# A change to a kernel

A Trainium2 kernel in raw Bass. Each change is traced through the code before it is run; then its result is given, and at the end why.

## The inputs

The reference program's inputs, by name, type and shape:

~~~text
dense_ctx: float32 [2048, 16]
ids: int32 [2048, 40]
tbl_0: float32 [1000, 32]
tbl_1: float32 [12500, 32]
tbl_2: float32 [1250, 32]
tbl_3: float32 [1250, 32]
tbl_4: float32 [12500, 32]
tbl_5: float32 [125000, 32]
tbl_6: float32 [125000, 32]
tbl_7: float32 [125000, 32]
tbl_8: float32 [12500, 32]
tbl_9: float32 [1250, 32]
tbl_10: float32 [1000, 32]
tbl_11: float32 [12500, 32]
tbl_12: float32 [12500, 32]
tbl_13: float32 [12500, 32]
tbl_14: float32 [125000, 32]
tbl_15: float32 [125000, 32]
tbl_16: float32 [1250, 32]
tbl_17: float32 [125000, 32]
tbl_18: float32 [12500, 32]
tbl_19: float32 [12500, 32]
tbl_20: float32 [12500, 32]
tbl_21: float32 [12500, 32]
tbl_22: float32 [1250, 32]
tbl_23: float32 [1250, 32]
tbl_24: float32 [1000, 32]
tbl_25: float32 [12500, 32]
tbl_26: float32 [12500, 32]
tbl_27: float32 [1250, 32]
tbl_28: float32 [1250, 32]
tbl_29: float32 [12500, 32]
tbl_30: float32 [1000, 32]
tbl_31: float32 [12500, 32]
tbl_32: float32 [12500, 32]
tbl_33: float32 [12500, 32]
tbl_34: float32 [1000, 32]
tbl_35: float32 [12500, 32]
tbl_36: float32 [1250, 32]
tbl_37: float32 [1250, 32]
tbl_38: float32 [1000, 32]
tbl_39: float32 [1000, 32]
W_top1: float32 [796, 512]
b_top1: float32 [512]
W_top2: float32 [512, 256]
b_top2: float32 [256]
W_top3: float32 [256, 1]
L0_rec_bilinear_matrices: float32 [780, 32, 32]
~~~

## The kernel

This version passes the check below. Parts that the changes do not touch are left out, as marked.

~~~python
import numpy as np
import concourse.bass as bass
import concourse.mybir as mybir
from contextlib import ExitStack
F32 = mybir.dt.float32
F16 = mybir.dt.float16
BF16 = mybir.dt.bfloat16
I32 = mybir.dt.int32
ALU = mybir.AluOpType
ACT = mybir.ActivationFunctionType
P = 128
FIELDS, DIM = 40, 32
BATCH, DENSE = 2048, 16
H1, H2 = 512, 256
CF = P // DIM
CHUNKS = FIELDS // CF
PAIRS = FIELDS * (FIELDS - 1) // 2
ROWS = [256, 512, 512, 512, 256]
OFF = [sum(ROWS[:o]) for o in range(len(ROWS))]
BLOCKS = len(ROWS)
NB = max(ROWS)
SUBS = NB // P
assert sum(ROWS) == BATCH
CHUNK_OF_STEP = [CHUNKS - 1 - c for c in range(CHUNKS)]
def units_of(a):
    twin = [(a, a)] if a % 2 == 0 else []
    across = [(a, J) for J in range(CHUNKS - 1, a, -1)]
    return across + twin if a else twin + across
UNITS = [u for a in CHUNK_OF_STEP for u in units_of(a)]
NU = len(UNITS)
FIRST_UNIT = {c: UNITS.index(units_of(a)[0]) for c, a in enumerate(CHUNK_OF_STEP) if units_of(a)}
UPT = 8
ZT = (NU + UPT - 1) // UPT
DENSE_SLOT = UPT - 1
assert NU % UPT < UPT and NU % UPT and DENSE == CF * CF
def slot_runs():
    runs = []
    for t in range(ZT):
        ks = range(t * UPT, min(NU, (t + 1) * UPT))
        for a in CHUNK_OF_STEP:
            js = [UNITS[k][1] for k in ks if UNITS[k][0] == a]
            first = min([k for k in ks if UNITS[k][0] == a], default=0) - t * UPT
            if a in js:
                runs.append((t, a, a, a, first))
                js.remove(a)
                first += 1
            if js:
                runs.append((t, a, min(js), max(js), first))
    return runs
RUNS = slot_runs()
SLOT = {(a, J): slot + J - lo for _, a, lo, hi, slot in RUNS for J in range(lo, hi + 1)}
assert len(SLOT) == NU
CYCLES, FIRST_CYCLE = [], []
for _o in range(BLOCKS):
    _k = 0
    FIRST_CYCLE.append(len(CYCLES))
    while _k < NU:
        _ks = [_k]
        while (len(_ks) * ROWS[_o] < NB and _ks[-1] + 1 < NU and (_ks[-1] + 1) % UPT
               and UNITS[_ks[-1] + 1][0] == UNITS[_k][0]):
            _ks.append(_ks[-1] + 1)
        CYCLES.append((_o, _ks))
        _k += len(_ks)
G = len(CYCLES)
FIRST_CYCLE.append(G)
CYCLE_OF = {(o, k): g for g, (o, ks) in enumerate(CYCLES) for k in ks}
def pair(i, j):
    return i * (FIELDS - 1) - i * (i - 1) // 2 + (j - i - 1)
W_WIDTH = [P * len(units_of(a)) for a in CHUNK_OF_STEP]
W_START = [sum(W_WIDTH[:c]) for c in range(CHUNKS)]
W_COLS = sum(W_WIDTH)
def w_col(a, J):
    return W_START[CHUNK_OF_STEP.index(a)] + P * (J - a - (a % 2))
def back_pairs(a):
    return [(CF - 1 - f, CF - 1 - g, pair(CF * (a + 1) + f, CF * (a + 1) + g))
            for f in range(CF) for g in range(f + 1, CF)]
W_LOADS = [0 if a == CHUNKS - 1 else CF + (len(back_pairs(a)) if a % 2 == 0 else 0) for a in CHUNK_OF_STEP]
W1_LOADS = []
for _t, _a, _lo, _hi, _slot in RUNS:
    for _i in range(CF * _a, CF * _a + CF):
        _j = max(CF * _lo, _i + 1)
        if _j < CF * _hi + CF:
            W1_LOADS.append((_t, DIM * (_i - CF * _a) + CF * _slot + _j - CF * _lo, pair(_i, _j), CF * _hi + CF - _j))
    if _lo == _a:
        for _r, _q, _p in back_pairs(_a):
            W1_LOADS.append((_t, DIM * _r + CF * _slot + _q, _p, 1))
for _r in range(CF):
# ... lines 88 to 100 stand in the diff
MISC_AT = {g: [] for g in range(-1, G)}
def depth(job):
    return KC if job[0] == "look" else MLP_DEPTH[job[2]]
def place(jobs, first, last):
    weight = {job: 3 * NB if job[0] == "look" else 4 * ROWS[job[1]] for job in jobs}
    total = sum(weight[job] * depth(job) for job in jobs)
    done = 0
    for job in jobs:
        JOBS.append(job)
        for i in range(depth(job)):
            MISC_AT[first + done * (last - first) // total].append(job + (i,))
# ... lines 112 to 136 stand in the diff
FIRST_TURN = [min(n for n, t in enumerate(TURNS) if t[0] == o) for o in range(BLOCKS)]
TWINS = [(o, a) for o in range(BLOCKS) for a in CHUNK_OF_STEP if a % 2 == 0]
TWIN_CYCLE = [CYCLE_OF[(o, UNITS.index((a, a)))] for o, a in TWINS]
TWIN_AT = {g: [] for g in range(-2, G)}
MIX_AT = {g: [] for g in range(-2, G)}
def turn_cycle(o, J):
    return next((g for g in TURN_AT if (o, CHUNK_OF_STEP.index(J)) in TURN_AT[g]), -2)
for _n, (_o, _a) in enumerate(TWINS):
# ... lines 145 to 150 stand in the diff
    if 0 <= _g + 1 < G:
# ... lines 152 to 163 stand in the diff
            return ctx.enter_context(nc.sbuf_tensor(name, shape, dt))
        def ps(name, shape):
            return ctx.enter_context(nc.psum_tensor(name, shape, F32))
        def sem(name):
            return ctx.enter_context(nc.semaphore(name))
        NL = len(LOOKED)
# ... lines 170 to 183 stand in the diff
        z = sb("z", [P, Z_SLOTS, NB])
        W1 = sb("W1", [P, ZT, H1])
        W2 = sb("W2", [P, H1 // P, H2])
        W3 = sb("W3", [P, H2 // P])
        b1 = sb("b1", [P, H1 // P])
# ... lines 189 to 203 stand in the diff
        select = sb("select", [P, 2 * DIM - CF])
        idx_rows = nc.dram_tensor("idx_rows", (NL, BATCH), F16).ap()
        U = ps("U", [P, 2 * U_SLOTS, NB])
        bank_z = ps("bank_z", [P, NB])
# ... lines 208 to 213 stand in the diff
        hi_split, rest_made, mid_split, mid_rest_made, low_split = (
            sem("hi_split"), sem("rest_made"), sem("mid_split"), sem("mid_rest_made"), sem("low_split"))
# ... lines 216 to 227 stand in the diff
        z_kept, z_read = sem("z_kept"), sem("z_read")
        mlp_full, misc_kept = sem("mlp_full"), sem("misc_kept")
        y_stored = sem("y_stored")
# ... lines 231 to 241 stand in the diff
            o, i = divmod(n, len(RINGED))
            return 2 * (CYCLE_OF[(o, UNITS.index((0, RINGED[i])))] + 1)
# ... lines 244 to 250 stand in the diff
            sp.dma_start(idx[:, 0:ROWS[0] // P, :], tiles[:, 0:ROWS[0] // P, :]).then_inc(ids_loaded, 16)
            def load_W(c):
                a = CHUNK_OF_STEP[c]
                for r in range(CF):
                    i = CF * a + r
                    first = i + 1 if a % 2 == 0 else CF * a + CF
                    at = w_col(a, a) + (r + 1) * DIM if a % 2 == 0 else w_col(a, a + 1)
                    if first < FIELDS:
                        sp.dma_start(W[r * DIM:(r + 1) * DIM, at:W_START[c] + W_WIDTH[c]
                                       ].rearrange("d (j e) -> d j e", e=DIM),
                                     bil[pair(i, first):pair(i, FIELDS - 1) + 1].rearrange("j d e -> d j e")
                                     ).then_inc(W_landed[c], 16)
                for r, q, p in back_pairs(a) if a % 2 == 0 else []:
# ... lines 264 to 274 stand in the diff
                for t in range(ROWS[o] // P):
                    sp.dma_start(dense[:, t, :, CF * DENSE_SLOT:],
                                 dense_ctx[OFF[o] + t * P:OFF[o] + t * P + P, :].rearrange("p (r s) -> p r s", s=CF)
                                 ).then_inc(dense_loaded, 16)
            def store_y(o):
                sp.wait_ge(misc_kept, JOB[("mlp", o, RESULTS - 1)] + 1)
                sp.dma_start(out[OFF[o]:OFF[o] + ROWS[o], :].rearrange("n o -> o n"), y[0:1, 0:ROWS[o]]
                             ).then_inc(y_stored, 16)
            load_tab(sp, 0, 36)
            load_tab(sp, 0, 37)
            sp.wait_ge(stage_zeroed, 1)
            load_tab(sp, 0, 38)
            load_tab(sp, 0, 39)
# ... lines 288 to 294 stand in the diff
            load_wide(1, 0)
# ... lines 296 to 321 stand in the diff
        @block.gpsimd
        def _(pool):
            nc.gpsimd.memset(ident[:], 0.0).then_inc(ident_made, 1)
            nc.gpsimd.iota(row_of_i[:], pattern=[[1, KC]], base=0, channel_multiplier=KC).then_inc(row_of_made, 1)
            pool.wait_ge(ident_made, 1)
# ... lines 327 to 340 stand in the diff
                                ap=idx[:, OFF[o] // P + t, field:field + 1], axis=0),
                        ).then_inc(gathered[n % R_SLOTS], 16)
        @block.scalar
# ... lines 344 to 357 stand in the diff
                act.wait_ge(summed, CYCLE_OF[(o, min(NU, t * UPT + UPT) - 1)] + 1)
                at = o * ZT + t
                if at >= Z_SLOTS:
                    earlier, part = divmod(at - Z_SLOTS, ZT)
                    if part < ZT - 1:
                        act.wait_ge(z_read, earlier * (ZT - 1) + part + 1)
                    else:
                        act.wait_ge(mlp_full, earlier * RESULTS + H1 // P)
                nc.scalar.activation(z[:, at % Z_SLOTS, 0:ROWS[o]], bank_z[:, 0:ROWS[o]], ACT.Copy
                                     ).then_inc(z_kept, 1)
            def keep_turn(o, c):
# ... lines 369 to 394 stand in the diff
                    act.wait_ge(multiplied, 2 * (TWIN_CYCLE[n - 1] + 1))
                wait_kept(o, a + 1)
                for r in range(CF):
                    nc.scalar.activation(x_twin[r * DIM:(r + 1) * DIM, 1, 0:N],
                                         x_of(o, a + 1)[(CF - 1 - r) * DIM:(CF - r) * DIM, :], ACT.Copy)
                for r in range(2):
                    nc.scalar.activation(x_twin[r * DIM:(r + 1) * DIM, 0, 0:N],
                                         x_of(o, a + 1)[(CF - 1 - r) * DIM:(CF - r) * DIM, :], ACT.Copy)
            def mix_twin(n):
                (o, a), N = TWINS[n], ROWS[TWINS[n][0]]
                wait_kept(o, a)
                nc.scalar.activation(x_twin[2 * DIM:, 0, 0:N], x_of(o, a)[2 * DIM:, :], ACT.Copy
                                     ).then_inc(twin_copied, 1)
            def keep_mlp(o, j, bank):
                N = ROWS[o]
                act.wait_ge(mlp_full, o * RESULTS + j + 1)
                if j < H1 // P:
                    done = nc.scalar.activation(h1[:, j, 0:N], bank[:, 0:N], ACT.Relu, bias=b1[:, j:j + 1])
                elif j < RESULTS - 1:
                    m = j - H1 // P
                    done = nc.scalar.activation(h2[:, m, 0:N], bank[:, 0:N], ACT.Relu, bias=b2[:, m:m + 1])
                else:
                    if o:
                        act.wait_ge(y_stored, o * 16)
                    done = nc.scalar.activation(y[0:1, 0:N], bank[0:1, 0:N], ACT.Copy)
                done.then_inc(misc_kept, 1)
            act.wait_ge(wide_full, 1)
            nc.scalar.activation(idx_wide[0][:, :, 0:ROWS[0]].rearrange("p (b s) n -> p b s n", s=2),
                                 U[0:KP, 4:6, :].rearrange("p b (s n) -> p b s n", s=2), ACT.Copy
                                 ).then_inc(wide_made, 1)
            split_hi(0)
            split_mid(0)
            act.wait_ge(idx_T_full, 1)
            nc.scalar.activation(idx_T, U[0:NL, 0:BATCH // NB, :].rearrange("p b n -> p (b n)"), ACT.Copy
                                 ).then_inc(idx_T_made, 1)
            act.wait_ge(idx_T_made, 1)
            act.dma_start(idx_rows[:, :], idx_T).then_inc(idx_stored, 16)
            keep_look(0, 0)
            split_hi(1)
            nc.scalar.activation(dense[:].rearrange("p t r d -> p t (r d)"),
                                 ident[:].unsqueeze(1).to_broadcast([P, SUBS, P]), ACT.Copy, scale=0.0)
            nc.scalar.activation(W1[:].rearrange("p t n -> p (t n)").rearrange("p (b n) -> p b n", n=P),
# ... lines 437 to 444 stand in the diff
                        keep_z(o, ks[-1] // UPT)
                if g == G:
                    break
                for kind, o, j, i in MISC_AT.get(g, []):
                    if i == JOB_PARTS[(kind, o, j)] - 1:
                        if kind == "look":
                            keep_look(o, j)
                        else:
                            keep_mlp(o, j, misc)
# ... lines 454 to 459 left out
            for j in range(RESULTS):
                keep_mlp(BLOCKS - 1, j, misc if j == 0 else U[:, j - 1, :])
        @block.vector
        def _(dve):
            nc.vector.memset(stage[0][3 * DIM:, 2:4, :], 0.0)
            nc.vector.memset(stage[1][3 * DIM:, 0:1, :], 0.0).then_inc(stage_zeroed, 1)
            dve.wait_ge(ident_made, 2)
# ... lines 467 to 504 stand in the diff
                N = ROWS[o]
                at = 2 * (U_USE[("half", g, h)] % U_SLOTS)
                to = prod[:, (2 * g + h) % P_SLOTS]
                if 2 * g + h >= P_SLOTS:
                    dve.wait_ge(summed, (2 * g + h - P_SLOTS) // 2 + 1)
                dve.wait_ge(U_made, 2 * g + h + 1)
                Js = [UNITS[k][1] for k in ks]
                m = 0
                while m < len(ks):
                    n = 1
                    if UNITS[ks[m]][0] == Js[m]:
                        if h == 0:
                            nc.vector.tensor_tensor(to[:, 0, m * N:(m + 1) * N], U[:, at, m * N:(m + 1) * N],
                                                    x_of(o, Js[m]), ALU.mult)
                            last = nc.vector.tensor_tensor(to[:, 1, m * N:(m + 1) * N],
                                                           U[:, at + 1, m * N:(m + 1) * N],
                                                           x_twin[:, 0, 0:N], ALU.mult)
                        else:
                            last = nc.vector.tensor_tensor(to[:, :, m * N:(m + 1) * N],
                                                           U[:, at:at + 2, m * N:(m + 1) * N],
                                                           x_twin[:, :, 0:N], ALU.mult)
                    else:
                        while (m + n < len(ks) and UNITS[ks[m + n]][0] != Js[m + n]
                               and Js[m] in RINGED and Js[m + n] in RINGED
# ... lines 529 to 532 left out
                        else:
                            xs = x_of(o, Js[m]).unsqueeze(1)
                        last = nc.vector.tensor_tensor(
                            to[:, :, m * N:(m + n) * N].rearrange("p r (m n) -> p r m n", m=n),
                            U[:, at:at + 2, m * N:(m + n) * N].rearrange("p r (m n) -> p r m n", m=n),
                            xs.unsqueeze(1).to_broadcast([P, 2, n, N]), ALU.mult)
                    m += n
                last.then_inc(multiplied, 1)
            dve.wait_ge(row_of_f_made, 1)
            for k in range(ONES):
# ... lines 543 to 549 stand in the diff
            nc.vector.memset(select[:], 0.0).then_inc(select_zeroed, 1)
            dve.wait_ge(select_zeroed, 1)
            for s in range(CF):
                at = CF * (UPT - 1) + s
                last = nc.vector.memset(select[s * DIM:(s + 1) * DIM, at:at + 1], 1.0)
            last.then_inc(constants, 1)
            for g in range(-1, G):
# ... lines 557 to 582 stand in the diff
                                                start=(k == 0 and part == 0), stop=(k == KC - 1 and part == 2),
                                                skip_group_check=True)
                last.then_inc(ones_used, 1)
            def wait_U(user):
                n = U_USE[user]
                if n >= U_SLOTS:
                    prior = U_USERS[n - U_SLOTS]
                    if prior[0] == "half":
                        pe.wait_ge(multiplied, 2 * prior[1] + prior[2] + 1)
                    else:
                        pe.wait_ge(turn_kept, TURN[prior[1:]] + 1)
                return 2 * (n % U_SLOTS)
            def turn(o, c):
                n = TURN[(o, c)]
# ... lines 597 to 607 stand in the diff
                last.then_inc(turned, 1)
            def project(g):
                o, ks = CYCLES[g]
# ... lines 611 to 621 stand in the diff
                    if UNITS[k] == (a, a):
                        pe.wait_ge(twin_copied, TWINS.index((o, a)) + 1)
                for h in range(2):
                    at = wait_U(("half", g, h))
                    for m, k in enumerate(ks):
                        at_W = w_col(a, UNITS[k][1])
                        for r in (2 * h, 2 * h + 1):
                            row = slice(r * DIM, (r + 1) * DIM)
                            if UNITS[k] != (a, a):
                                last = nc.tensor.matmul(U[:, at + r % 2, m * N:(m + 1) * N], W[row, at_W:at_W + P],
                                                        x_of(o, a)[row, :], start=True, stop=True,
                                                        skip_group_check=True)
                                continue
                            for side in range(2):
                                own = side == 0 and r == 0 or side == 1 and r < CF - 1
                                x = x_of(o, a)[row, :] if own else x_twin[row, 1, 0:N]
                                last = nc.tensor.matmul(U[side * P // 2:(side + 1) * P // 2, at + r % 2,
                                                          m * N:(m + 1) * N],
                                                        W[row, at_W + side * P // 2:at_W + (side + 1) * P // 2], x,
                                                        start=True, stop=True, skip_group_check=True)
                    last.then_inc(U_made, 1)
            def sum_up(g):
                o, ks = CYCLES[g]
                N, t = ROWS[o], ks[0] // UPT
                if ks[0] % UPT == 0 and g:
                    pe.wait_ge(z_kept, o * ZT + t)
                pe.wait_ge(multiplied, 2 * g + 2)
                for m, k in enumerate(ks):
                    slot = SLOT[UNITS[k]]
                    sel = select[:, CF * (UPT - 1 - slot):CF * (UPT - 1 - slot) + DIM]
                    for r in range(CF):
                        last = nc.tensor.matmul(bank_z[r * DIM:(r + 1) * DIM, 0:N], sel,
                                                prod[:, (2 * g + r // 2) % P_SLOTS, r % 2, m * N:(m + 1) * N],
                                                start=(k == t * UPT), stop=(k % UPT == UPT - 1),
                                                skip_group_check=True)
                if ks[-1] == NU - 1:
                    pe.wait_ge(dense_loaded, 16 * sum(ROWS[:o + 1]) // P)
                    for h in range(N // P):
                        for r in range(CF):
                            last = nc.tensor.matmul(bank_z[r * DIM:(r + 1) * DIM, h * P:(h + 1) * P],
                                                    dense[:, h, r, :], ident[:], start=False, stop=True,
                                                    skip_group_check=True)
                last.then_inc(summed, 1)
            def mlp(o, j, t, bank):
                N, depth = ROWS[o], MLP_DEPTH[j]
                if o == 0 and j == 0 and t == 0:
                    pe.wait_ge(mlp_loaded, 16 * MLP_LOADS)
                if j == 0:
                    pe.wait_ge(z_kept, o * ZT + t + 1)
                for q in range(CF if j < RESULTS - 1 else 1):
                    if j < H1 // P:
                        lhs = W1[:, t, j * P + q * DIM:j * P + (q + 1) * DIM]
                        rhs = z[:, (o * ZT + t) % Z_SLOTS, 0:N]
                    elif j < RESULTS - 1:
                        m = j - H1 // P
                        lhs = W2[:, t, m * P + q * DIM:m * P + (q + 1) * DIM]
                        rhs = h1[:, t, 0:N]
                    else:
                        lhs, rhs = W3[:, t:t + 1], h2[:, t, 0:N]
                    res = bank[q * DIM:(q + 1) * DIM, 0:N] if j < RESULTS - 1 else bank[0:1, 0:N]
                    last = nc.tensor.matmul(res, lhs, rhs, start=(t == 0), stop=(t == depth - 1),
                                            skip_group_check=True)
                if t == depth - 1:
                    last.then_inc(mlp_full, 1)
                elif j == H1 // P - 1:
                    last.then_inc(z_read, 1)
            pe.wait_ge(ident_h_made, 1)
            pe.wait_ge(idx_h_made, 1)
            for s in range(CF):
                for t in range(ROWS[0] // P):
                    last = nc.tensor.matmul(U[0:KP, 4 + s // 2, (s % 2 * (ROWS[0] // P) + t) * P:][:, 0:P],
                                            idx_h[:, t, s:s + 1].to_broadcast([P, KP]), ident_h[:],
# ... lines 694 to 700 stand in the diff
            last.then_inc(idx_T_full, 1)
            for k in range(KC):
                look(0, 0, k)
            pe.wait_ge(constants, 1)
            pe.wait_ge(idx_T_made, 1)
            for g in range(-2, G):
                if 0 <= g + 1 < G:
# ... lines 708 to 710 left out
                for kind, o, j, i in MISC_AT.get(g, []):
                    if kind == "look":
                        look(o, j, i)
                    else:
                        if i == 0:
                            pe.wait_ge(misc_kept, JOB[(kind, o, j)])
                        mlp(o, j, i, misc)
                for o, c in TURN_AT[g]:
                    turn(o, c)
            o, n = BLOCKS - 1, JOB[("mlp", BLOCKS - 1, 0)]
            pe.wait_ge(misc_kept, n)
            for t in range(ZT - 1):
                mlp(o, 0, t, misc)
            sum_up(G - 1)
            for j in range(1, H1 // P):
                for t in range(ZT - 1):
                    mlp(o, j, t, U[:, j - 1, :])
            for j in range(H1 // P):
                mlp(o, j, ZT - 1, misc if j == 0 else U[:, j - 1, :])
            for t in range(H1 // P):
                pe.wait_ge(misc_kept, n + t + 1)
                for j in (4, 5):
                    mlp(o, j, t, U[:, j - 1, :])
            for t in range(H2 // P):
                pe.wait_ge(misc_kept, n + 4 + t + 1)
                mlp(o, 6, t, U[:, 5, :])
def kernel(**inputs):
# ... lines 738 to 741 left out
    for name, value in inputs.items():
# ... lines 743 to 745 left out
    out = nc.dram_tensor("out_y", (BATCH, 1), F32, kind="ExternalOutput").ap()
    dlrm_tower(nc, args["dense_ctx"], args["ids"], [args[f"tbl_{f}"] for f in range(FIELDS)], args["W_top1"],
# ... lines 748 to 750 left out
~~~

## The check

Each version is built for the chip and then run in the instruction-level simulator with its race detector on. The run must end, and the outputs must be finite and agree with the reference within bounds. A version can fail by a data race, a semaphore race, a deadlock, NaN or inf, wrong values, a read of memory that it has not written, or a refusal by the build. The simulator fills memory that was never written with NaN and refuses most reads of bytes that still belong to an earlier tile. The race detector takes semaphore waits and drains, with what follows from them, as order. Queue order serves between TensorE's matmuls and transposes, except in the row-tile case below; on another engine it does not order a compute instruction's write after an earlier compute instruction's read, whatever the distance. It also counts as data races, when nothing orders them, two engines on one PSUM bank and 32-partition quadrant, reads included; two matmuls from different row tiles of one tiling mode into one bank and quadrant; and two Pool instructions in which different Q7 cores both read or both write the same 16 partitions, the cores being counted from each operand's start partition. A wait on an engine's compute instruction covers its earlier compute instructions. Most reads of SBUF or PSUM bytes last written under another tensor's name are refused, padding included.

## Change 1, to the kernel above

~~~diff
--- before.py
+++ after.py
@@ -88,13 +88,28 @@
     W1_LOADS.append((ZT - 1, DIM * _r + CF * DENSE_SLOT, PAIRS + CF * _r, CF))
 MLP_LOADS = len(W1_LOADS) + 4
 KC, KP = 10, 125
-LOOKED = [36, 37, 38, 39, 0, 2, 3]
-GROUPS = [(9, [36, 37, 38, 39]), (0, [0, 2, 3])]
-VOCAB = {36: 1250, 37: 1250, 38: 1000, 39: 1000, 0: 1000, 2: 1250, 3: 1250}
-GATHERED = [[f for f in range(CF) if CF * a + f not in LOOKED] for a in CHUNK_OF_STEP]
-GROUP_OF_STEP = {CHUNK_OF_STEP.index(a): q for q, (a, _) in enumerate(GROUPS)}
-RINGED = [J for J in CHUNK_OF_STEP if J not in [a for a, _ in GROUPS]]
-LOOK_COL = {(o, J): sum(ROWS[:o]) * len(GROUPS) + ROWS[o] * q for o in range(BLOCKS) for q, (J, _) in enumerate(GROUPS)}
+GROUPS = [[36, 37, 38, 39], [0, 2, 3], [24, 9, 22, 23], [28, 30, 27]]
+LOOKED = [f for fs in GROUPS for f in fs]
+VOCAB = {36: 1250, 37: 1250, 38: 1000, 39: 1000, 0: 1000, 2: 1250, 3: 1250, 24: 1000, 9: 1250, 22: 1250, 23: 1250,
+         28: 1250, 30: 1000, 27: 1250}
+FIRST_LOOK = [0, 0, 1, 1]
+SPLIT_ORDER = [0, 1, 3, 2]
+SPLIT_AT = {1: 1, 3: 4, 2: 7}
+def looks_of(o, J):
+    return [q for q, fs in enumerate(GROUPS) if o >= FIRST_LOOK[q] and any(f // CF == J for f in fs)]
+def gathered_fields(o, a):
+    return [f for f in range(CF) if not any(CF * a + f in GROUPS[q] for q in looks_of(o, a))]
+GATHERED = {(o, c): gathered_fields(o, a) for o in range(BLOCKS) for c, a in enumerate(CHUNK_OF_STEP)}
+def pieces(fields):
+    found = []
+    for f in fields:
+        J, q = f // CF, f % CF
+        if found and found[-1][0] == J and found[-1][2] == q and found[-1][1] != 1:
+            found[-1] = (J, found[-1][1], q + 1)
+        else:
+            found.append((J, q, q + 1))
+    return found
+RINGED = CHUNK_OF_STEP[1:-1]
 MLP_DEPTH = [ZT] * (H1 // P) + [H1 // P] * (H2 // P) + [H2 // P]
 RESULTS = len(MLP_DEPTH)
 JOBS = [("look", 0, 0)]
@@ -112,25 +127,23 @@
             done += weight[job]
 def mlp_jobs(o, js=range(RESULTS)):
     return [("mlp", o, j) for j in js]
-place([("look", o, q) for o, q in ((1, 0), (0, 1), (2, 0), (1, 1), (3, 0))], 0, FIRST_CYCLE[1])
-place(mlp_jobs(0, (0, 1)) + [("look", 2, 1)] + mlp_jobs(0, (2, 3)) + [("look", 4, 0)] + mlp_jobs(0, (4, 5))
-      + [("look", 3, 1)] + mlp_jobs(0, (6,)) + [("look", 4, 1)], FIRST_CYCLE[1], FIRST_CYCLE[2] - 1)
-for _o in range(2, BLOCKS):
-    place(mlp_jobs(_o - 1), FIRST_CYCLE[_o], FIRST_CYCLE[_o + 1] - 1)
+place([("look", 1, 0), ("look", 0, 1), ("look", 1, 3), ("look", 1, 2)], 0, FIRST_CYCLE[1])
+for _o in range(1, BLOCKS):
+    _mlp, _next = mlp_jobs(_o - 1), _o + 1 < BLOCKS
+    place(_mlp[:2] + [("look", _o, 1)] + _mlp[2:4] + [("look", _o + 1, 0)] * _next + _mlp[4:]
+          + [("look", _o + 1, 3), ("look", _o + 1, 2)] * _next, FIRST_CYCLE[_o], FIRST_CYCLE[_o + 1] - 1)
 for _j in range(RESULTS):
     JOBS.append(("mlp", BLOCKS - 1, _j))
 JOB = {job: n for n, job in enumerate(JOBS)}
 JOB_PARTS = {job: depth(job) for job in JOBS}
 LOOK_ORDER = [job[1:] for job in JOBS if job[0] == "look"]
 LOOK_PART = {(o, q, k): n * KC + k for n, (o, q) in enumerate(LOOK_ORDER) for k in range(KC)}
-assert len(LOOK_ORDER) == len(GROUPS) * BLOCKS
-WIDE_ORDER = [[o for o, g in LOOK_ORDER if g == q] for q in range(len(GROUPS))]
-assert all(w == list(range(BLOCKS)) for w in WIDE_ORDER)
-TABS_SPLIT_AT = 1
+assert all(LOOK_ORDER.index((o, q)) >= 0 for q in range(len(GROUPS)) for o in range(FIRST_LOOK[q], BLOCKS))
+SPLIT = {q: n for n, q in enumerate(SPLIT_ORDER)}
 TURN_AT = {g: [] for g in range(-2, G)}
 for _o in range(BLOCKS):
     for _c in range(CHUNKS):
-        if GATHERED[_c]:
+        if GATHERED[(_o, _c)]:
             TURN_AT[max(-2, CYCLE_OF[(_o, FIRST_UNIT[_c])] - (3 if _o else 2))].append((_o, _c))
 TURNS = [t for g in range(-2, G) for t in TURN_AT[g]]
 TURN = {t: n for n, t in enumerate(TURNS)}
@@ -145,6 +158,7 @@
     _mix = max(turn_cycle(_o, _a), TWIN_CYCLE[_n] - 3)
     MIX_AT[_mix].append(_n)
     TWIN_AT[min(_mix, max(turn_cycle(_o, _a + 1), TWIN_CYCLE[_n - 1] + 1 if _n else -2))].append(_n)
+BURST, PAUSE = 8, 3
 U_SLOTS = 3
 U_USERS = []
 for _g in range(-2, G):
@@ -152,12 +166,12 @@
         U_USERS += [("half", _g + 1, 0), ("half", _g + 1, 1)]
     U_USERS += [("turn",) + t for t in TURN_AT[_g]]
 U_USE = {user: n for n, user in enumerate(U_USERS)}
-X_SLOTS, R_SLOTS, P_SLOTS, Z_SLOTS, ONES = 10, 12, 6, 10, 4
-assert all(sum(m[0] == "look" for m in ms) <= ONES // 2 for ms in MISC_AT.values())
+X_SLOTS, R_SLOTS, P_SLOTS, Z_SLOTS, ONES = 10, 8, 6, 10, 4
+assert all(sum(m[0] == "look" for m in ms) < ONES for ms in MISC_AT.values())
 def x_slot(o, J):
     return (o * len(RINGED) + RINGED.index(J)) % X_SLOTS
 def turned_with(slot, n):
-    return sum((ROWS[o] // P) * len(GATHERED[c]) for o, c in TURNS[:n + 1] if TURN[(o, c)] % R_SLOTS == slot)
+    return sum((ROWS[o] // P) * len(GATHERED[(o, c)]) for o, c in TURNS[:n + 1] if TURN[(o, c)] % R_SLOTS == slot)
 def dlrm_tower(nc, dense_ctx, ids, tables, W_top1, b_top1, W_top2, b_top2, W_top3, bil, out):
     with ExitStack() as ctx:
         def sb(name, shape, dt=F32):
@@ -170,14 +184,14 @@
         idx = sb("idx", [P, BATCH // P, FIELDS], I32)
         idx_h = sb("idx_h", [P, BATCH // P, NL], F16)
         ident_h = sb("ident_h", [P, P], F16)
-        idx_wide = [sb(f"idx_wide{q}", [KP, len(fs), NB], F16) for q, (_, fs) in enumerate(GROUPS)]
+        idx_wide = [sb(f"idx_wide{n}", [KP, CF, NB], F16) for n in range(2)]
         row_of = sb("row_of", [P, KC])
         row_of_i = sb("row_of_i", [P, KC], I32)
         tabs = sb("tabs", [P, NL, 3, KC * DIM], BF16)
         ones = sb("ones", [KP, ONES, CF, NB], BF16)
         rows = sb("rows", [P, R_SLOTS, SUBS, CF, DIM])
         x_T = sb("x_T", [P, X_SLOTS, NB])
-        x_look = sb("x_look", [P, BATCH * len(GROUPS)])
+        x_look = sb("x_look", [P, 3, NB])
         x_twin = sb("x_twin", [P, 2, NB])
         W = sb("W", [P, W_COLS])
         prod = sb("prod", [P, P_SLOTS, 2, NB])
@@ -189,15 +203,14 @@
         b2 = sb("b2", [P, H2 // P])
         h1 = sb("h1", [P, H1 // P, NB])
         h2 = sb("h2", [P, H2 // P, NB])
-        y = sb("y", [1, NB])
+        y = sb("y", [P, NB])
         prods = prod[:].rearrange("p s r n -> p (s r n)")
         spare_z = z[:, ZT:, :].rearrange("p s n -> p (s n)")
-        spare_h = h2[:].rearrange("p m n -> p (m n)")
-        T0, T1 = (len(fs) * KC * DIM for _, fs in GROUPS)
-        stage = [prods[:, 0:T0].rearrange("p (f n) -> p f n", n=KC * DIM),
-                 spare_z[:, 0:T1].rearrange("p (f n) -> p f n", n=KC * DIM)]
-        rest = [prods[:, T0:2 * T0].rearrange("p (f n) -> p f n", n=KC * DIM),
-                spare_h[:, 0:T1].rearrange("p (f n) -> p f n", n=KC * DIM)]
+        spare_h, spare_h1, spare_W = (t[:].rearrange("p m n -> p (m n)") for t in (h2, h1, W2))
+        TABS = [len(fs) * KC * DIM for fs in GROUPS]
+        stage = [prods[:, 0:TABS[0]], spare_z[:, 0:TABS[1]], spare_h1[:, 0:TABS[2]], spare_W[:, 0:TABS[3]]]
+        rest = [prods[:, TABS[0]:2 * TABS[0]], spare_h[:, 0:TABS[1]], spare_z[:, 0:TABS[2]], spare_h[:, 0:TABS[3]]]
+        stage, rest = ([t.rearrange("p (f n) -> p f n", n=KC * DIM) for t in ts] for ts in (stage, rest))
         idx_T = h1[:].rearrange("p m n -> p (m n)")[0:NL, :].bitcast(F16)[:, 0:BATCH]
         dense = sb("dense", [P, SUBS, CF, DIM])
         ident = sb("ident", [P, P])
@@ -208,6 +221,7 @@
         misc = ps("misc", [P, NB])
         ids_loaded, ids_rest_loaded = sem("ids_loaded"), sem("ids_rest_loaded")
         W_zeroed, stage_zeroed, W1_zeroed = sem("W_zeroed"), sem("stage_zeroed"), sem("W1_zeroed")
+        late_stage_zeroed = sem("late_stage_zeroed")
         select_zeroed, constants = sem("select_zeroed"), sem("constants")
         ident_made, row_of_made = sem("ident_made"), sem("row_of_made")
         tabs_landed = [sem(f"tabs_landed{q}") for q in range(len(GROUPS))]
@@ -216,12 +230,12 @@
         idx_h_made, idx_h_rest_made, idx_T_full, idx_T_made = sem("idx_h_made"), sem("idx_h_rest_made"), sem("idx_T_full"), sem("idx_T_made")
         ident_h_made, wide_full, wide_made = sem("ident_h_made"), sem("wide_full"), sem("wide_made")
         idx_stored = sem("idx_stored")
-        wide_landed = [sem(f"wide_landed{q}") for q in range(len(GROUPS))]
+        wide_landed = [sem(f"wide_landed{n}") for n in range(2)]
         row_of_f_made = sem("row_of_f_made")
         ones_made, ones_used = sem("ones_made"), sem("ones_used")
         gathered = [sem(f"gathered{s}") for s in range(R_SLOTS)]
         turned, turn_kept = sem("turned"), sem("turn_kept")
-        twin_copied = sem("twin_copied")
+        twin_copied, paused = sem("twin_copied"), sem("paused")
         W_landed = [sem(f"W_landed{c}") for c in range(CHUNKS)]
         mlp_loaded = sem("mlp_loaded")
         U_made, multiplied, summed = sem("U_made"), sem("multiplied"), sem("summed")
@@ -231,11 +245,11 @@
         dense_loaded = sem("dense_loaded")
         block = ctx.enter_context(nc.Block())
         def load_tab(queue, q, f):
-            queue.dma_start(stage[q][0:VOCAB[f] // KC, GROUPS[q][1].index(f), :],
+            queue.dma_start(stage[q][0:VOCAB[f] // KC, GROUPS[q].index(f), :],
                             tables[f].rearrange("(p k) d -> p (k d)", k=KC)).then_inc(tabs_landed[q], 16)
         def group_cols(q):
-            at = LOOKED.index(GROUPS[q][1][0])
-            return slice(at, at + len(GROUPS[q][1]))
+            at = LOOKED.index(GROUPS[q][0])
+            return slice(at, at + len(GROUPS[q]))
         def tab_cols(h):
             return slice(h * KC // 2 * DIM, (h + 1) * KC // 2 * DIM)
         def last_use(n):
@@ -244,7 +258,14 @@
         def x_of(o, J):
             if J in RINGED:
                 return x_T[:, x_slot(o, J), 0:ROWS[o]]
-            return x_look[:, LOOK_COL[(o, J)]:LOOK_COL[(o, J)] + ROWS[o]]
+            return x_look[:, o % 2 if J else 2, 0:ROWS[o]]
+        def free_of(o, J):
+            if J in RINGED:
+                n = o * len(RINGED) + RINGED.index(J) - X_SLOTS
+                return last_use(n) if n >= 0 else 0
+            if J == 0:
+                return 2 * FIRST_CYCLE[o]
+            return 2 * (CYCLE_OF[(o - 2, UNITS.index((0, J)))] + 1) if o > 1 else 0
         @block.sync
         def _(sp):
             tiles = ids.rearrange("(t p) f -> p t f", p=P)
@@ -264,11 +285,12 @@
                     at = w_col(a, a) + q * DIM
                     sp.dma_start(W[r * DIM:(r + 1) * DIM, at:at + DIM], bil[p]).then_inc(W_landed[c], 16)
             def load_wide(o, q):
-                if o:
-                    sp.wait_ge(ones_made, (LOOK_ORDER.index((o - 1, q)) + 1) * KC)
-                sp.dma_start(idx_wide[q][:, :, 0:ROWS[o]],
+                n = LOOK_ORDER.index((o, q))
+                if n > 1:
+                    sp.wait_ge(ones_made, (n - 1) * KC)
+                sp.dma_start(idx_wide[n % 2][:, 0:len(GROUPS[q]), 0:ROWS[o]],
                              idx_rows[group_cols(q), OFF[o]:OFF[o] + ROWS[o]].partition_broadcast(KP)
-                             ).then_inc(wide_landed[q], 16)
+                             ).then_inc(wide_landed[n % 2], 16)
             def load_dense(o):
                 if o:
                     sp.wait_ge(summed, FIRST_CYCLE[o])
@@ -288,7 +310,7 @@
             sp.dma_start(idx[:, ROWS[0] // P:, :], tiles[:, ROWS[0] // P:, :]).then_inc(ids_rest_loaded, 16)
             sp.wait_ge(W_zeroed, 1)
             load_W(1)
-            for f in GROUPS[1][1]:
+            for f in GROUPS[1]:
                 load_tab(sp, 1, f)
             load_W(2)
             sp.wait_ge(idx_stored, 16)
@@ -296,26 +318,32 @@
             load_wide(0, 1)
             load_W(3)
             load_W(4)
+            sp.wait_ge(late_stage_zeroed, 1)
+            for q in (3, 2):
+                for f in GROUPS[q]:
+                    load_tab(sp, q, f)
             sp.wait_ge(W1_zeroed, 1)
             load_dense(0)
-            load_wide(2, 0)
             for c in range(5, CHUNKS):
                 load_W(c)
-            load_wide(1, 1)
-            load_wide(3, 0)
-            for t, row, at, m in W1_LOADS:
+            load_wide(1, 3)
+            for t, row, at, m in W1_LOADS[:len(W1_LOADS) // 2]:
                 sp.dma_start(W1[row:row + m, t, :], W_top1[at:at + m, :]).then_inc(mlp_loaded, 16)
+            load_wide(1, 2)
+            for t, row, at, m in W1_LOADS[len(W1_LOADS) // 2:]:
+                sp.dma_start(W1[row:row + m, t, :], W_top1[at:at + m, :]).then_inc(mlp_loaded, 16)
+            sp.wait_ge(rest_made, 2 * SPLIT[3] + 2)
             sp.dma_start(W2[:], W_top2.rearrange("(m p) n -> p m n", p=P)).then_inc(mlp_loaded, 16)
             with nc.allow_non_contiguous_dma(reason="biases and output column, a few values"):
                 sp.dma_start(W3[:], W_top3.rearrange("(m p) o -> p (m o)", p=P)).then_inc(mlp_loaded, 16)
                 sp.dma_start(b1[:], b_top1.rearrange("(m p) -> p m", p=P)).then_inc(mlp_loaded, 16)
                 sp.dma_start(b2[:], b_top2.rearrange("(m p) -> p m", p=P)).then_inc(mlp_loaded, 16)
-            load_wide(2, 1)
-            load_wide(4, 0)
-            load_wide(3, 1)
-            load_wide(4, 1)
             for o in range(1, BLOCKS):
+                load_wide(o, 1)
                 load_dense(o)
+                if o + 1 < BLOCKS:
+                    for q in (0, 3, 2):
+                        load_wide(o + 1, q)
                 store_y(o - 1)
             store_y(BLOCKS - 1)
             sp.wait_ge(y_stored, 16 * BLOCKS)
@@ -327,14 +355,27 @@
             nc.gpsimd.affine_select(out=ident[:], in_=ident[:], compare_op=ALU.not_equal, fill=1.0, base=0,
                                     pattern=[[-1, P]], channel_multiplier=1).then_inc(ident_made, 1)
             pool.wait_ge(ids_loaded, 16)
+            pool.wait_ge(ident_made, 2)
+            begun = pauses = 0
             for n, (o, c) in enumerate(TURNS):
                 if n >= R_SLOTS:
                     pool.wait_ge(turned, n - R_SLOTS + 1)
-                for f in GATHERED[c]:
+                left = ROWS[o] // P * len(GATHERED[(o, c)]) - 1
+                for f in GATHERED[(o, c)]:
                     field = CF * CHUNK_OF_STEP[c] + f
-                    if n == FIRST_TURN[1] and f == GATHERED[c][0]:
+                    if n == FIRST_TURN[1] and f == GATHERED[(o, c)][0]:
                         pool.wait_ge(ids_rest_loaded, 16)
                     for t in range(ROWS[o] // P):
+                        if begun and begun % BURST == 0:
+                            pool.wait_ge(gathered[slot], landed)
+                            for _ in range(PAUSE):
+                                if pauses:
+                                    pool.wait_ge(paused, pauses)
+                                nc.gpsimd.memset(y[DIM:2 * DIM, :], 0.0).then_inc(paused, 1)
+                                pauses += 1
+                        begun += 1
+                        slot, landed = n % R_SLOTS, 16 * (turned_with(n % R_SLOTS, n) - left)
+                        left -= 1
                         nc.gpsimd.indirect_dma_start(
                             out=rows[:, n % R_SLOTS, t, f, :], out_offset=None, in_=tables[field][:, :],
                             in_offset=bass.IndirectOffsetOnAxis(
@@ -344,14 +385,14 @@
         def _(act):
             def split_hi(q):
                 fs = group_cols(q)
-                act.wait_ge(tabs_landed[q], 16 * len(GROUPS[q][1]))
+                act.wait_ge(tabs_landed[q], 16 * len(GROUPS[q]))
                 for h in range(2):
                     nc.scalar.activation(tabs[0:KP, fs, 0, tab_cols(h)], stage[q][0:KP, :, tab_cols(h)], ACT.Copy
                                          ).then_inc(hi_split, 1)
             def split_mid(q):
                 fs = group_cols(q)
                 for h in range(2):
-                    act.wait_ge(rest_made, 2 * q + h + 1)
+                    act.wait_ge(rest_made, 2 * SPLIT[q] + h + 1)
                     nc.scalar.activation(tabs[0:KP, fs, 1, tab_cols(h)], rest[q][0:KP, :, tab_cols(h)], ACT.Copy
                                          ).then_inc(mid_split, 1)
             def keep_z(o, t):
@@ -369,26 +410,27 @@
                 n, N = TURN[(o, c)], ROWS[o]
                 at = 2 * (U_USE[("turn", o, c)] % U_SLOTS)
                 J = CHUNK_OF_STEP[c]
-                if J in RINGED and o * len(RINGED) + RINGED.index(J) >= X_SLOTS:
-                    act.wait_ge(multiplied, last_use(o * len(RINGED) + RINGED.index(J) - X_SLOTS))
+                if free_of(o, J):
+                    act.wait_ge(multiplied, free_of(o, J))
                 act.wait_ge(turned, n + 1)
-                lo, hi = DIM * GATHERED[c][0], DIM * GATHERED[c][-1] + DIM
-                nc.scalar.activation(x_of(o, J)[lo:hi, :], U[lo:hi, at, 0:N], ACT.Copy).then_inc(turn_kept, 1)
+                for _, lo, hi in pieces([CF * J + f for f in GATHERED[(o, c)]]):
+                    last = nc.scalar.activation(x_of(o, J)[lo * DIM:hi * DIM, :], U[lo * DIM:hi * DIM, at, 0:N],
+                                                ACT.Copy)
+                last.then_inc(turn_kept, 1)
             def keep_look(o, q):
-                N, (J, fs) = ROWS[o], GROUPS[q]
                 act.wait_ge(ones_used, LOOK_PART[(o, q, KC - 1)] + 1)
-                if q == 1:
-                    nc.scalar.activation(x_of(o, J)[0:DIM, :], misc[0:DIM, 0:N], ACT.Copy)
-                    last = nc.scalar.activation(x_of(o, J)[2 * DIM:, :], misc[2 * DIM:, 0:N], ACT.Copy)
-                else:
-                    last = nc.scalar.activation(x_of(o, J), misc[:, 0:N], ACT.Copy)
+                for J, lo, hi in pieces(GROUPS[q]):
+                    if free_of(o, J):
+                        act.wait_ge(multiplied, free_of(o, J))
+                    last = nc.scalar.activation(x_of(o, J)[lo * DIM:hi * DIM, :], misc[lo * DIM:hi * DIM, 0:ROWS[o]],
+                                                ACT.Copy)
                 last.then_inc(misc_kept, 1)
             def wait_kept(o, J):
                 c = CHUNK_OF_STEP.index(J)
-                if GATHERED[c]:
+                if GATHERED[(o, c)]:
                     act.wait_ge(turn_kept, TURN[(o, c)] + 1)
-                if c in GROUP_OF_STEP:
-                    act.wait_ge(misc_kept, JOB[("look", o, GROUP_OF_STEP[c])] + 1)
+                for q in looks_of(o, J):
+                    act.wait_ge(misc_kept, JOB[("look", o, q)] + 1)
             def copy_twin(n):
                 (o, a), N = TWINS[n], ROWS[TWINS[n][0]]
                 if n:
@@ -437,8 +479,11 @@
                                  ident[:].unsqueeze(1).to_broadcast([P, ZT * H1 // P, P]), ACT.Copy, scale=0.0
                                  ).then_inc(W1_zeroed, 1)
             for g in range(-2, G + 1):
-                if g == TABS_SPLIT_AT + 1:
-                    split_mid(1)
+                for q, at in SPLIT_AT.items():
+                    if g == at - 1 and q > 1:
+                        split_hi(q)
+                    if g == at + 1:
+                        split_mid(q)
                 if g >= 1:
                     o, ks = CYCLES[g - 1]
                     if ks[-1] % UPT == UPT - 1 or ks[-1] == NU - 1:
@@ -467,38 +512,42 @@
             nc.vector.tensor_copy(ident_h[:], ident[:]).then_inc(ident_h_made, 1)
             dve.wait_ge(row_of_made, 1)
             nc.vector.tensor_copy(row_of[:], row_of_i[:]).then_inc(row_of_f_made, 1)
-            def to_half(t0, t1):
-                nc.vector.tensor_copy(idx_h[:, t0:t1, 0:4], idx[:, t0:t1, 36:40])
-                nc.vector.tensor_copy(idx_h[:, t0:t1, 4:5], idx[:, t0:t1, 0:1])
-                return nc.vector.tensor_copy(idx_h[:, t0:t1, 5:7], idx[:, t0:t1, 2:4])
+            beside = [(LOOKED.index(f), f, n) for f, n in ((36, 4), (0, 1), (2, 2), (24, 1), (9, 1), (22, 2), (28, 1),
+                                                           (30, 1), (27, 1))]
+            def to_half(t0, t1, runs):
+                for at, f, n in runs:
+                    last = nc.vector.tensor_copy(idx_h[:, t0:t1, at:at + n], idx[:, t0:t1, f:f + n])
+                return last
             dve.wait_ge(ids_loaded, 16)
-            to_half(0, ROWS[0] // P).then_inc(idx_h_made, 1)
+            to_half(0, ROWS[0] // P, beside[:1]).then_inc(idx_h_made, 1)
             for a in range(0, CHUNKS, 2):
                 zero = nc.vector.memset(W[:, w_col(a, a):w_col(a, a) + P], 0.0)
             zero.then_inc(W_zeroed, 1)
+            nc.vector.memset(stage[2][3 * DIM:, 0:1, :], 0.0)
+            nc.vector.memset(stage[3][3 * DIM:, 1:2, :], 0.0).then_inc(late_stage_zeroed, 1)
             def split_rest(q):
                 fs = group_cols(q)
                 for h in range(2):
-                    dve.wait_ge(hi_split, 2 * q + h + 1)
+                    dve.wait_ge(hi_split, 2 * SPLIT[q] + h + 1)
                     nc.vector.tensor_tensor(rest[q][0:KP, :, tab_cols(h)], stage[q][0:KP, :, tab_cols(h)],
                                             tabs[0:KP, fs, 0, tab_cols(h)], ALU.subtract).then_inc(rest_made, 1)
             def split_low(q):
                 fs = group_cols(q)
                 for h in range(2):
-                    dve.wait_ge(mid_split, 2 * q + h + 1)
+                    dve.wait_ge(mid_split, 2 * SPLIT[q] + h + 1)
                     nc.vector.tensor_tensor(tabs[0:KP, fs, 2, tab_cols(h)], rest[q][0:KP, :, tab_cols(h)],
                                             tabs[0:KP, fs, 1, tab_cols(h)], ALU.subtract).then_inc(low_split, 1)
             def one_hot(o, q, k):
-                N, fs = ROWS[o], GROUPS[q][1]
-                n = LOOK_PART[(o, q, k)]
+                N, fs = ROWS[o], GROUPS[q]
+                n, job = LOOK_PART[(o, q, k)], LOOK_ORDER.index((o, q))
                 if k == 0:
-                    if o == 0 and q == 0:
+                    if job == 0:
                         dve.wait_ge(wide_made, 1)
                     else:
-                        dve.wait_ge(wide_landed[q], 16 * (o + q))
+                        dve.wait_ge(wide_landed[job % 2], 16 * ((job + 1) // 2))
                 if n >= ONES:
                     dve.wait_ge(ones_used, n - ONES + 1)
-                nc.vector.tensor_scalar(ones[:, n % ONES, 0:len(fs), 0:N], idx_wide[q][:, :, 0:N],
+                nc.vector.tensor_scalar(ones[:, n % ONES, 0:len(fs), 0:N], idx_wide[job % 2][:, 0:len(fs), 0:N],
                                         row_of[0:KP, k:k + 1], None, ALU.is_equal).then_inc(ones_made, 1)
             def multiply(g, h):
                 o, ks = CYCLES[g]
@@ -543,7 +592,8 @@
                 one_hot(0, 0, k)
             split_rest(0)
             dve.wait_ge(ids_rest_loaded, 16)
-            to_half(ROWS[0] // P, BATCH // P).then_inc(idx_h_rest_made, 1)
+            to_half(ROWS[0] // P, BATCH // P, beside[:1])
+            to_half(0, BATCH // P, beside[1:]).then_inc(idx_h_rest_made, 1)
             split_low(0)
             for k in range(ONES, KC):
                 one_hot(0, 0, k)
@@ -557,26 +607,27 @@
                 if g >= 0:
                     multiply(g, 0)
                     multiply(g, 1)
-                if g == TABS_SPLIT_AT:
-                    split_rest(1)
-                if g == TABS_SPLIT_AT + 1:
-                    split_low(1)
+                for q, at in SPLIT_AT.items():
+                    if g == at:
+                        split_rest(q)
+                    if g == at + 1:
+                        split_low(q)
                 for kind, o, q, k in MISC_AT.get(g + 1, []):
                     if kind == "look":
                         one_hot(o, q, k)
         @block.tensor
         def _(pe):
             def look(o, q, k):
-                N, (J, fs) = ROWS[o], GROUPS[q]
+                N, fs = ROWS[o], GROUPS[q]
                 n, job = LOOK_PART[(o, q, k)], JOB[("look", o, q)]
                 if k == 0 and job:
                     pe.wait_ge(misc_kept, job)
-                if o == 0 and k % (KC // 2) == 0:
-                    pe.wait_ge(low_split, 2 * q + k // (KC // 2) + 1)
+                if o == FIRST_LOOK[q] and k % (KC // 2) == 0:
+                    pe.wait_ge(low_split, 2 * SPLIT[q] + k // (KC // 2) + 1)
                 pe.wait_ge(ones_made, n + 1)
                 for part in range(3):
                     for s, field in enumerate(fs):
-                        f = field - CF * J
+                        f = field % CF
                         last = nc.tensor.matmul(misc[f * DIM:(f + 1) * DIM, 0:N],
                                                 tabs[0:KP, LOOKED.index(field), part, k * DIM:(k + 1) * DIM],
                                                 ones[:, n % ONES, s, 0:N],
@@ -597,11 +648,11 @@
                 at = wait_U(("turn", o, c))
                 pe.wait_ge(gathered[n % R_SLOTS], 16 * turned_with(n % R_SLOTS, n))
                 for t in range(ROWS[o] // P):
-                    if len(GATHERED[c]) == CF:
+                    if len(GATHERED[(o, c)]) == CF:
                         last = nc.tensor.transpose(U[:, at, t * P:(t + 1) * P],
                                                    rows[:, n % R_SLOTS, t].rearrange("p f d -> p (f d)"), ident[:])
                     else:
-                        for f in GATHERED[c]:
+                        for f in GATHERED[(o, c)]:
                             last = nc.tensor.matmul(U[f * DIM:(f + 1) * DIM, at, t * P:(t + 1) * P],
                                                     rows[:, n % R_SLOTS, t, f, :], ident[:], start=True, stop=True,
                                                     skip_group_check=True)
@@ -611,11 +662,11 @@
                 N, a = ROWS[o], UNITS[ks[0]][0]
                 c = CHUNK_OF_STEP.index(a)
                 if ks[0] == FIRST_UNIT[c]:
-                    if GATHERED[c]:
+                    if GATHERED[(o, c)]:
                         pe.wait_ge(turn_kept, TURN[(o, c)] + 1)
-                    looked = 0 if c == 1 else c
-                    if looked in GROUP_OF_STEP:
-                        pe.wait_ge(misc_kept, JOB[("look", o, GROUP_OF_STEP[looked])] + 1)
+                    for J in [a, CHUNKS - 1] if c == 1 else [a]:
+                        for q in looks_of(o, J):
+                            pe.wait_ge(misc_kept, JOB[("look", o, q)] + 1)
                     if o == 0:
                         pe.wait_ge(W_landed[c], 16 * W_LOADS[c])
                 for k in ks:
@@ -694,7 +745,7 @@
                                             start=True, stop=True, skip_group_check=True)
             last.then_inc(wide_full, 1)
             for t in range(BATCH // P):
-                if t == ROWS[0] // P:
+                if t == 0:
                     pe.wait_ge(idx_h_rest_made, 1)
                 last = nc.tensor.matmul(U[0:NL, t // SUBS, t % SUBS * P:(t % SUBS + 1) * P], idx_h[:, t, :], ident_h[:],
                                         start=True, stop=True, skip_group_check=True)
~~~

### Trace

1. Hunks in order.
- Constants: `GROUPS` goes to four lists over mixed chunks. `VOCAB` grows; `FIRST_LOOK`, `SPLIT_ORDER`, `SPLIT_AT`, `GATHERED[(o, c)]` and `pieces` are new; `RINGED` is chunks 8..1.
- `place` calls: block 0 hosts looks (1,0), (0,1), (1,3), (1,2); later blocks mix MLP and looks.
- `BURST`, `PAUSE`; `R_SLOTS` 12 to 8.
- SBUF: two `idx_wide` buffers shared by all groups, `x_look` of 3 slots, `y` on 128 partitions, `stage`/`rest` aliases on prod, z, h1, h2, W2.
- Semaphores: `late_stage_zeroed`, `paused`, `wide_landed` by parity.
- `free_of`; SP order of loads; Pool pauses.
- ACT: `split_mid`, `keep_turn`, `keep_look`, `wait_kept`, splits in the loop.
- DVE: `to_half`, late memsets, splits, `one_hot`.
- PE: `look`, `turn`, `project`, the idx_T wait.

2. Geometry first. `units_of` gives 10, 8, 8, 6, 6, 4, 4, 2, 2, 0 units for a = 0..9, so NU = 50 and ZT = 7. Block 0 has 256 rows, so two units per cycle. All chunk counts are even, so block 0 has 25 cycles and `FIRST_CYCLE[1]` = 25. Chunk 0 holds k = 40..49: (0,0),(0,9) in cycle 20, (0,8),(0,7) in cycle 21, up to (0,2),(0,1) in cycle 24.

3. Space. `tabs` grows by 13,440 bytes, `idx_wide` by 1,024 and `idx_h` by 224. `rows` loses 8,192 and `x_look` loses 10,240. The sum falls.

4. Do the staging aliases overlap in time? `stage[2]` lies in h1, where idx_T occupies partitions 0..13. The late memset touches partitions 96 up, and SP loads the tables after `sp.wait_ge(idx_stored, 16)`. The short tables are 24 at index 0 and 30 at index 1, which matches the two memsets. `stage[3]` uses 960 of W2's 1,024 columns, and W2's load waits on `rest_made` 6, which counts group 3's rest (SPLIT[3] = 2). No overlap there.

5. `rest[1]` and `rest[3]` share h2. DVE reads `rest[1]` at g = 2 in `split_low(1)` and writes `rest[3]` at g = 4. Before that write stands `multiply(4, 1)`, which waits on `U_made` 10. Its project passed `wait_U` on a user three back: half (3,0) with no turn between, half (3,1) with one. That `multiplied` covers the earlier DVE read. ACT's read is covered by `mid_split`. This orders the pair for those cases; more turns between were not worked out.

6. `wide_landed` parity: job 2 waits 16 on semaphore 0, its first load, since job 0 uses `wide_made`. Job 3 waits 32 on semaphore 1, after jobs 1 and 3. Load n waits `ones_made` (n-1)*10, so job n-2 has finished reading. The counts agree.

7. Pool pauses: `memset(y[DIM:2 * DIM, :], 0.0)` touches partitions 32..63, while y's results live in partition 0. Each memset waits for the previous through `paused`. The `gathered` wait is on the full count issued so far on that slot, so no partial fill can meet it.

8. `x_look`: chunk 9 alternates by `o % 2` and is freed by block o-2's unit (0,9). Its later reads in that block are none, since (0,9) is the last unit against 9. Chunk 0 has slot 2, freed by `2 * FIRST_CYCLE[o]`. For o = 0 that value is 0, so no wait is made and none is needed.

9. Now `keep_look` with `free_of` on ring chunks. Question: can ACT stand there long enough to stop the engines it waits for? Where are the looks placed? Four looks of ten equal parts go over 0..25, so part p lands at p*25//40.
- (1,0): p 0..9, g 0..5.
- (0,1): p 10..19, g 6..11.
- (1,3): p 20..29, g 12..18 (29*25//40 = 18).
- (1,2): p 30..39, g 18..24 (30*25//40 = 18).

10. ACT at g = 18 reaches part 9 of (1,3) and calls `keep_look(1, 3)`. `pieces([28, 30, 27])` gives (7,0,1), (7,2,3), (6,3,4). For chunk 7, n = 8 + 1 = 9, so n - 10 is negative and there is no wait. For chunk 6, n = 8 + 2 = 10, `x_slot` 0, so `free_of` returns `last_use(0)`. That is `2 * (CYCLE_OF[(0, UNITS.index((0, 8)))] + 1)` = 2 * 22 = 44. So `act.wait_ge(multiplied, 44)` stands before the last piece and before `last.then_inc(misc_kept, 1)`.

11. What must happen for `multiplied` 44? DVE adds two per cycle, so cycles 20 and 21 must be multiplied. Those wait for `U_made` 41..44, made by `project(20)` and `project(21)`. PE projects g+1 in iteration g, by `if 0 <= g + 1 < G:`; the three lines under it are left out, but the condition shows the look-ahead. So these projections are in PE iterations 19 and 20.

12. Does PE get past iteration 18? Its MISC list there holds (1,3) part 9, then (1,2) part 0. In `look(1, 2, 0)`, `if k == 0 and job: pe.wait_ge(misc_kept, job)`. JOBS is (0,0), (1,0), (0,1), (1,3), (1,2), so job = 4. `misc_kept` reaches 4 only through `keep_look(1, 3)`. PE waits for ACT; ACT waits for DVE's cycles 20 and 21; DVE waits for PE. At most cycles 0..19 are multiplied, so `multiplied` stops at 40.

13. Can another engine break the cycle? `multiplied` is incremented only in `multiply`, and `misc_kept` only in ACT's `keep_look` and `keep_mlp`. ACT runs in program order and does not pass its wait. Even were PE past this, ACT could not run `keep_z(0, 4)` at g = 20, although `multiply(21)` needs only `summed` 19. The first cycle is closed already, with no timing in it.

14. The remaining places. `keep_look(1, 2)` at g = 24 waits for chunk 2's slot 4, freed by (0,4) in cycle 23, count 48, which earlier projections supply; that one would pass. `project` and `wait_kept` take every look of the chunk. The idx_T transposes now wait for `idx_h_rest_made` at t = 0, and DVE reaches that after `split_rest(0)`, fed by ACT's `split_hi(0)`; no loop there.

15. Weighing: no data race was found in the places worked out before g = 18, and the circle PE, ACT, DVE at g = 18 holds on every schedule. The forecast is a deadlock, at `act.wait_ge(multiplied, free_of(o, J))` in `keep_look(1, 3)` against PE's `misc_kept` 4.

Verdict before the run: it deadlocks (chance of passing: 4 in 100).

### Result

The version deadlocked.

~~~text
DeadlockException: Deadlock detected!
simulate(): machine quiescent with 10 timeline(s) still parked — deadlock:
  Core 0: PE waits for ACT, ACT waits for DVE, DVE waits for PE.
  Core 0: PE is stuck at I-5357 (EventSemaphore, just before kernel.py:631): misc_kept (Sem161) is 3 and must be >= 4. ACT I-2129 (Activation, kernel.py:425) would add 1, but ACT is stuck at it; 49 more instructions would add to it.
  Core 0: ACT is stuck at I-2129 (Activation, kernel.py:425): multiplied (Sem156) is 40 and must be >= 44. DVE I-3015 (TensorTensor, kernel.py:584) would add 1, but comes 2 instructions after I-3013, where DVE is stuck; 359 more instructions would add to it.
  Core 0: DVE is stuck at I-3013 (TensorTensor, kernel.py:566): U_made (Sem155) is 40 and must be >= 41. PE I-5384 (Matmult, kernel.py:682) would add 1, but comes 23 instructions after I-5357, where PE is stuck; 359 more instructions would add to it.
  Core 0: SP is stuck at I-249 (DMACopy, kernel.py:298): summed (Sem157) is 18 and must be >= 25. PE I-5400 (Matmult, kernel.py:704) would add 1, but comes 37 instructions after I-5357, where PE is stuck; 181 more instructions would add to it.
  Core 0: PL is stuck at I-897 (Regis
~~~

## Trying a fix

Steps 10 to 12 found this fault: `keep_look(1, 3)` needs `multiplied` 44 before `misc_kept` reaches 4, while `U_made` stands at 40. The ring's distance of ten sets it off. An eleventh slot keeps chunk 6 of block 1 off block 0's data; reordering would leave `look(1, 2)` waiting too.

~~~diff
--- before.py
+++ after.py
@@ -167,5 +167,5 @@
     U_USERS += [("turn",) + t for t in TURN_AT[_g]]
 U_USE = {user: n for n, user in enumerate(U_USERS)}
-X_SLOTS, R_SLOTS, P_SLOTS, Z_SLOTS, ONES = 10, 8, 6, 10, 4
+X_SLOTS, R_SLOTS, P_SLOTS, Z_SLOTS, ONES = 11, 8, 6, 10, 4
 assert all(sum(m[0] == "look" for m in ms) < ONES for ms in MISC_AT.values())
 def x_slot(o, J):
~~~

Entries 9 and 10 now wait for nothing. `keep_look(1, 2)`, at g = 24, needs at most `multiplied` 46; later looks also meet only cycles behind them. The slot adds 2,048 bytes against 3,744 saved. Block 4 now wraps between chunks 8 and 7, in one cycle; the left-out end of the joining condition likely tests adjacent slots. That, and faults hidden after g = 18, are the risks. Chance of passing: 77 in 100.

The patched version passed the check.

The pass confirms that one more ring slot cures the circle and that SBUF held it; the wait on a free slot stays in `keep_look`, so no order was added. Nothing of the change is given up but 2,048 bytes of the 3,744 saved. The forecast guessed at the left-out end of the joining condition; the pass fits that guess. The patched version was not run on a chip.

## Why change 1 failed

The rule comes from the code: a wait may not sit ahead of the increment that its own supplier needs. Before the change `keep_look` had no wait for a free slot: it wrote `x_look`, which had its own columns for each block, and only `keep_turn` waited for the ring.

A chip would hang too: these are plain semaphore waits, and the Trainium skill's page "Debugging Trainium Hangs" lists an unsatisfiable set of waits as a cause. Not run there.

The trace in hindsight. The forecast of a deadlock was right. Steps 9 to 13 decided it, and they hold.

Step 11 rested on left-out lines for the place of `project`; the printed count of `U_made` bears it out. Step 5 left the case of more turns open, and step 14 covered only chunk 2 of look (1,2). The patched version keeps the h2 aliasing of step 5 and passed the race detector, which settles that doubt for the simulator.

To carry over. When a copy that releases a shared bank gains a wait for a ring slot to be free, compute the slot's freeing count and check that the engine held up by the unreleased bank is not one that must still supply it, itself or through another engine; here one slot more removed the wait.
